# A change to a kernel

A Trainium2 kernel in raw Bass. Each change is traced through the code before it is run; then its result is given, and at the end why.

## The inputs

The reference program's inputs, by name, type and shape:

~~~text
L0_attn_x: float32 [4, 2048, 256]
L0_attn_sin: float32 [1369, 16]
L0_attn_cos: float32 [1369, 16]
L0_attn_w_qkv: float32 [256, 768]
L0_attn_b_qkv: float32 [768]
L0_attn_w_proj: float32 [256, 256]
L0_attn_b_proj: float32 [256]
L0_ffn_w_gate: float32 [704, 256]
L0_ffn_w_up: float32 [704, 256]
L0_ffn_w_down: float32 [256, 704]
~~~

## The kernel

This version passes the check below. Parts that the changes do not touch are left out, as marked.

~~~python
from contextlib import ExitStack
import concourse.bass as bass
from concourse import mybir
F32 = mybir.dt.float32
BF16 = mybir.dt.bfloat16
I32 = mybir.dt.int32
ALU = mybir.AluOpType
ACT = mybir.ActivationFunctionType
AX = mybir.AxisListType
P = 128
B, N, C = 4, 2048, 256
H, DH = 16, 16
HALF = DH // 2
G = B * H
ROPE = 1369
PRE = N - ROPE
FF = 704
FH = FF // 2
BLK = 16
CT = C // P
CHUNK = 512
CHUNKS = N // CHUNK
NCH = B * CHUNKS
KT = N // P
TILES = B * KT
SCALE = 0.25
EPS = 1e-5
PARTS = 3
STACK = 6 * DH
ROWS = STACK + PARTS
UNROLL = 4
FK = [(0, 128), (128, 128), (256, FH - 256)]
BELOW = 1.0 + 2.0 ** -22
ROUND = 1.5 * 2.0 ** 22
EXPONENT = 0x7F800000
TILES_S = KT * CHUNKS
S_BANKS, T_BANKS, O_BANK = 4, 3, 7
AHEAD = 4
RING = []
for _i in range(TILES_S):
    RING.append(("s", _i, 0))
    if _i == AHEAD - 1:
        RING.append(("m", CHUNKS - 1, -1))
    elif _i % 16 == AHEAD - 1:
        RING.append(("m", _i // 16 - 1, 0))
VAR_STEPS = 6
LN_STEPS = 6
class Turn:
    def __init__(self, eng, i):
        self.eng, self.i, self.products = eng, i, {}
    def __mul__(self, k):
        if k not in self.products:
            self.products[k] = self.eng.snap(self.i * k)
        return self.products[k]
class At:
    def __init__(self, i, c):
        self.i, self.c, self.u = i, c, c % UNROLL
    def times(self, k, plus=0):
        return self.i * (UNROLL * k) + (self.c * k + plus)
    def back(self, steps):
        return At(self.i, self.c - steps)
    def static(self, c):
        return isinstance(self.i, int) and self.c == c
    def quad(self, k, plus=0):
        return self.i * k + (self.c // UNROLL * k + plus)
def wait_after(eng, sem, value):
    if not isinstance(value, int) or value > 0:
        eng.wait_ge(sem, value)
def run_steps(eng, total, stages):
    longest = max(lag for lag, _ in stages)
    first = -(-(longest + UNROLL) // UNROLL) * UNROLL
    last = total // UNROLL * UNROLL
    def straight(s):
        for lag, fn in stages:
            if 0 <= s - lag < total:
                fn(At(0, s - lag))
    if last - first < UNROLL:
        first = last = total + longest
    for s in range(first):
        straight(s)
    if last > first:
        with eng.Fori(0, (last - first) // UNROLL) as register:
            i = Turn(eng, register)
            for u in range(UNROLL):
                for lag, fn in stages:
                    fn(At(i, first + u - lag))
        for s in range(last, total + longest):
            straight(s)
def ring_place(kind, i):
    return next(q for q, (k, j, _) in enumerate(RING) if (k, j) == (kind, i))
def t_bank(i):
    return S_BANKS + (i % T_BANKS if i < TILES_S - 1 else 1)
def before_in_bank(i):
    d = 1
    while t_bank((i - d) % TILES_S) != t_bank(i):
        d += 1
    return d
def each_head(eng, first, fn):
    turns = (G - first) // UNROLL
    for g in range(first):
        fn(At(0, g))
    with eng.Fori(0, turns) as register:
        i = Turn(eng, register)
        for j in range(UNROLL):
            fn(At(i, first + j))
    for g in range(first + turns * UNROLL, G):
        fn(At(0, g))
def layer_kernel(nc, x, xT, sinT, cosT, w_qk, w_v, b_qk, b_v, w_proj, b_proj, w_gate, w_up, w_down, eye, out):
    nc.disable_value_cache = True
    ctx = ExitStack()
    with ctx:
        def sb(name, shape, dt=F32):
            return ctx.enter_context(nc.sbuf_tensor(name, shape, dt))
        def sem(name):
            return ctx.enter_context(nc.semaphore(name))
        qk_dram = nc.dram_tensor("qk_parts", (B, 4, PARTS, 2, 8, HALF, N), BF16, kind="Internal").ap()
        qk_heads = qk_dram.rearrange("b (m k) j s h d t -> (b m) k j s h d t", k=2)
        att_dram = nc.dram_tensor("att", (G, DH + 1, N), F32, kind="Internal").ap()
        inv_dram = nc.dram_tensor("inverse_sums", (G, N), F32, kind="Internal").ap()
        ps = ctx.enter_context(nc.psum_tensor("ps", [P, 8, 512], F32))
        ident = sb("ident", [P, P])
        ident16 = sb("ident16", [P, P], BF16)
        v_all = sb("v_all", [P, B * H * KT * DH])
        wgT = sb("wgT", [P, CT, FF])
        wuT = sb("wuT", [P, CT, FF])
        wdT = sb("wdT", [P, 6, C])
        wp = sb("wp", [P, CT, C])
        bp_bc = sb("bp_bc", [P, C])
        ones = sb("ones", [P, 4])
# ... lines 130 to 132 left out
        def carve():
            at = [0]
            def take(words, pattern=None, dt=F32, **dims):
                a = arena[:, at[0]:at[0] + words]
                at[0] += words
                assert at[0] <= arena_words
                if dt != F32:
                    a = a.bitcast(dt)
                return a.rearrange(pattern, **dims) if pattern else a
            return take
        take = carve()
        q_f = [take(4 * CHUNK, "p (m t) -> p m t", m=4) for _ in range(2)]
# ... lines 145 to 148 left out
        sin_t = take(N)
        xt = [take(CT * CHUNK, "p (c t) -> p c t", c=CT) for _ in range(2)]
        wqk = take(CT * 2 * C, "p (c n) -> p c n", c=CT)
        wv = take(CT * C, "p (c n) -> p c n", c=CT)
        bqk = take(4)
        bv_bc = take(C)
        WB = (6 * C + 6 * C + 2 * FF) // BLK
# ... lines 156 to 170 left out
        sum_t = [take(KT) for _ in range(4)]
        at_r = [take(CT * P, "p (c t) -> p c t", c=CT) for _ in range(4)]
        sm_r = [take(CT * P, "p (c t) -> p c t", c=CT) for _ in range(4)]
        xr_r = [take(C) for _ in range(4)]
        y_r = [take(C) for _ in range(4)]
        x1_r = [take(C) for _ in range(4)]
        xh_r = [take(C) for _ in range(4)]
        xm_r = [take(C) for _ in range(2)]
        xhT_r = [take(C, "p (c t) -> p c t", c=CT) for _ in range(2)]
        y2_r = [take(C) for _ in range(4)]
        o_r = [take(C) for _ in range(4)]
        hT_r = [take(6 * P, "p (k t) -> p k t", k=6) for _ in range(2)]
        bn1, bn2 = (take(24, "p (t s) -> p t s", s=6) for _ in range(2))
        std1, std2, rstd1, rstd2, shift1, shift2, ln_t, ln_d = (take(4) for _ in range(8))
        sum1, sum2, var1, var2 = (take(4) for _ in range(4))
        x_am, x_sc, x_inv = ([take(C // BLK) for _ in range(2)] for _ in range(3))
        h_am, h_sc, h_inv = ([take(FF // BLK) for _ in range(2)] for _ in range(3))
        hh_r = [v_all[:, i * FF:(i + 1) * FF] for i in range(4)]
# ... lines 189 to 210 left out
        xq_step, xr_step, xh_done, xhT_psum, xhT_out = (sem(n) for n in ("xq_step", "xr_step", "xh_done", "xhT_psum", "xhT_out"))
        gu_psum, e_done, h_done = (sem(n) for n in ("gu_psum", "e_done", "h_done"))
        hq_step, hr_step, hq_done, hT_psum, hT_out, dn_psum = (sem(n) for n in (
            "hq_step", "hr_step", "hq_done", "hT_psum", "hT_out", "dn_psum"))
        var1_step, var2_step = sem("var1_step"), sem("var2_step")
        y2_done, y2_step, std2_done, ln2_step, o_done = (sem(n) for n in ("y2_done", "y2_step", "std2_done", "ln2_step", "o_done"))
# ... lines 217 to 219 left out
        LEFT = FF - 5 * P
        block = ctx.enter_context(nc.Block())
        @block.sync
        def _(sp):
# ... lines 224 to 226 left out
            sp.dma_start(wd_n, w_down.rearrange("(r p) f -> p r f", p=P)).then_inc(wffn_in, 16)
            sp.dma_start(ident[:, :], eye).then_inc(ident_in, 16)
            sp.dma_start(wqk, w_qk.rearrange("(c p) n -> p c n", p=P)).then_inc(wa_in, 16)
            sp.dma_start(wv, w_v.rearrange("(c p) n -> p c n", p=P)).then_inc(wa_in, 16)
# ... lines 231 to 239 left out
            def load_x(n):
                wait_after(sp, v_psum, n.times(2, -2))
                sp.dma_start(xt[n.u % 2], xT.rearrange("(c p) t -> p c t", p=P)[:, :, bass.ds(n.times(CHUNK), CHUNK)]
                             ).then_inc(xt_in[n.u % 2], 16)
            def store_parts(n):
                sp.wait_ge(parts_ready, n.times(1, 1))
                for j in range(PARTS):
                    dst = qk_dram[n.quad(1)].rearrange("m j s h d t -> j (s h d) m t")
                    sp.dma_start(dst[j, :, :, n.u * CHUNK:(n.u + 1) * CHUNK], part[n.u % 2][:, j]
                                 ).then_inc(parts_out[n.u % 2], 16)
            run_steps(sp, NCH, [(0, load_x), (3, store_parts)])
            for p in range(2):
                sp.wait_ge(parts_out[p], 16 * PARTS * NCH // 2)
            def load_stack(bm, h8):
                slot = h8 % 4
                for i, j in enumerate((0, 0, 0, 1, 1, 2)):
                    sp.dma_start(qs[slot][DH * i:DH * i + DH, :], qk_heads[bm, 0, j, :, h8]).then_inc(slot_in[slot], 16)
                for i, n in ((0, 3), (3, 2), (5, 1)):
                    sp.dma_start(ks[slot][DH * i:DH * i + DH * n, :], qk_heads[bm, 1, 0:n, :, h8]
                                 ).then_inc(slot_in[slot], 16)
# ... lines 260 to 292 left out
            def load_tile(b, q, c):
                if not isinstance(q, int):
                    sp.wait_ge(y_done, b * KT + q * 4 + (c - 3))
                for ct in range(CT):
                    heads, tokens = slice(ct * 8, ct * 8 + 8), bass.ds(q * (4 * P) + c * P, P)
                    sp.dma_start(at_r[c][:, ct], att_v[b, heads, 0:DH, tokens]).then_inc(c_in[c], 16)
                    sp.dma_start(sm_r[c][:, ct], inv_v[b, heads, tokens].unsqueeze(1).broadcast_to([8, DH, P])
                                 ).then_inc(c_in[c], 16)
                sp.dma_start(xr_r[c], x[bass.ds(b * N + q * (4 * P) + c * P, P), :]).then_inc(c_in[c], 16)
# ... lines 302 to 312 left out
            with sp.Fori(1, B) as b:
                with sp.Fori(0, KT // 4) as q:
                    for c in range(4):
                        load_tile(b, q, c)
        @block.tensor
        def _(pe):
            pe.wait_ge(ident_in, 16)
            pe.wait_ge(w_quant, 2)
            n = 0
            for nat in (wg_n, wu_n):
                for ct in range(CT):
                    for r0, nr in ((0, 4), (4, 2)):
                        wait_after(pe, wt_out, n - 3)
                        for r in range(r0, r0 + nr):
                            rows = min(P, FF - r * P)
                            mm = nc.tensor.transpose(ps[:, n % 4, (r - r0) * P:(r - r0) * P + rows],
                                                     nat[0:rows, r, ct * P:ct * P + P], ident[0:rows, 0:rows])
                        mm.then_inc(wt_psum, 1)
                        n += 1
            for hf in range(2):
                for r in range(CT):
                    wait_after(pe, wt_out, n - 3)
                    for j, (f0, nf) in enumerate(FK):
                        mm = nc.tensor.transpose(ps[0:nf, n % 4, j * P:j * P + P],
                                                 wd_n[:, r, hf * FH + f0:hf * FH + f0 + nf], ident[:, :])
                    mm.then_inc(wt_psum, 1)
                    n += 1
            pe.wait_ge(wt_out, 12)
            pe.wait_ge(wa_in, 64)
            def project(n):
                p = n.u % 2
                pe.wait_ge(xt_in[p], n.quad(32, 16 * (n.u // 2 + 1)))
                for m in range(4):
                    wait_after(pe, qk_out, n.times(4, m - 3))
                    for c in range(CT):
                        mm = nc.tensor.matmul(ps[:, m, :], wqk[:, c, m * P:(m + 1) * P], xt[p][:, c],
                                              start=(c == 0), stop=(c == CT - 1))
                    mm.then_inc(qk_psum, 1)
                for v in range(2):
                    wait_after(pe, v_out, n.times(2, v - 1))
                    for t in range(2):
                        for c in range(CT):
                            mm = nc.tensor.matmul(ps[:, 4 + v, t * C:(t + 1) * C],
                                                  xt[p][:, c, (2 * v + t) * P:(2 * v + t + 1) * P], wv[:, c],
                                                  start=(c == 0), stop=(c == CT - 1))
                    mm.then_inc(v_psum, 1)
            run_steps(pe, NCH, [(0, project)])
            pe.wait_ge(b_const, 2)
            pe.wait_ge(prep, 5)
            pe.wait_ge(qk_out, 4 * NCH)
            pe.wait_ge(v_out, 2 * NCH)
            def ring_free(g, q):
                back = q - S_BANKS
                if g.static(0) and back >= 0 and RING[back][2] < 0:
                    back -= S_BANKS
                if g.static(G):
                    back -= S_BANKS
                if g.static(0) and back < 0:
                    return
                kind, i, head_off = RING[back]
                h = g.back((1 if back < 0 else 0) - head_off)
                if kind == "s":
                    pe.wait_ge(s_done, h.times(TILES_S, i + 1))
                else:
                    pe.wait_ge(mt_out, h.times(CHUNKS, i + 1))
            def s_tile(g, i):
                if i == 0:
                    pe.wait_ge(slot_in[g.u], g.quad(144, 144))
                q = ring_place("s", i)
                ring_free(g, q)
                qt, kc = i // CHUNKS, i % CHUNKS
                nc.tensor.matmul(ps[:, q % S_BANKS, :], qs[g.u][0:STACK, qt * P:(qt + 1) * P],
                                 ks[g.u][0:STACK, kc * CHUNK:(kc + 1) * CHUNK],
                                 start=True, stop=True).then_inc(s_psum, 1)
            def m_tile(g, r):
                pe.wait_ge(m_split, g.times(CHUNKS, r + 1))
                q = ring_place("m", r)
                ring_free(g.back(RING[q][2]), q)
                bank = ps[96:99, q % S_BANKS, :].bitcast(BF16)
                for t in range(4):
                    mm = nc.tensor.transpose(bank[:, t * P:(t + 1) * P], mp[g.u % 2][:, 4 * r + t, 0:PARTS], ident16[:, :])
                mm.then_inc(mt_psum, 1)
            def t_tile(g, kb, qb):
                i = kb * CHUNKS + qb
                if kb == 0:
                    pe.wait_ge(mt_out, g.times(CHUNKS, qb + 1))
                wait_after(pe, p_ready, g.times(TILES_S, i - before_in_bank(i) + 1))
                nc.tensor.matmul(ps[:, t_bank(i), :], ks[g.u][0:ROWS, kb * P:(kb + 1) * P],
                                 qs[g.u][0:ROWS, qb * CHUNK:(qb + 1) * CHUNK],
                                 start=True, stop=True).then_inc(t_psum, 1)
            def pv(g, kb):
                if kb == 0:
                    pe.wait_ge(v_staged, g.times(1, 1))
                    wait_after(pe, o_out, g.times(1))
                pe.wait_ge(p_ready, g.times(TILES_S, CHUNKS * (kb + 1)))
                for qb in range(CHUNKS):
                    mm = nc.tensor.matmul(ps[32 * qb:32 * qb + 32, O_BANK, :], vs[g.u % 2][:, kb, :],
                                          pt[kb % 2][:, qb * CHUNK:(qb + 1) * CHUNK],
                                          start=(kb == 0), stop=(kb == KT - 1))
                mm.then_inc(pv_step, 1)
            def head(g):
                nxt, after = g.back(-1), g.back(-2)
                for kb in range(KT):
                    for qb in range(CHUNKS):
                        t_tile(g, kb, qb)
                        i = kb * CHUNKS + qb + AHEAD
                        if i < TILES_S and not g.static(G - 1):
                            s_tile(nxt, i)
                        elif i >= TILES_S and not g.static(G - 1) and not g.static(G - 2):
                            s_tile(after, i - TILES_S)
                    if kb % 4 == 3 and not g.static(G - 1):
                        m_tile(nxt, kb // 4)
                    if kb:
                        pv(g, kb - 1)
                    elif not g.static(0):
                        pv(g.back(1), KT - 1)
            for kind, i, head_off in RING:
                if kind == "s":
                    s_tile(At(0, 0), i)
                elif not head_off:
                    m_tile(At(0, 0), i)
            for i in range(AHEAD):
                s_tile(At(0, 1), i)
            m_tile(At(0, 0), CHUNKS - 1)
            each_head(pe, 1, head)
            pv(At(0, G - 1), KT - 1)
            pe.wait_ge(wp_in, 32)
            pe.wait_ge(o_out, G)
            pe.wait_ge(s_done, G * TILES_S)
            def proj(n):
                pe.wait_ge(att_n, n.times(1, 1))
                wait_after(pe, y_done, n.times(1))
                for ct in range(CT):
                    mm = nc.tensor.matmul(ps[:, 0, 0:C], at_r[n.u][:, ct], wp[:, ct], start=(ct == 0), stop=(ct == CT - 1))
                mm.then_inc(proj_psum, 1)
            def xT_tile(n):
                pe.wait_ge(xh_done, n.times(1, 1))
                wait_after(pe, hT_out, n.times(2, -4))
                for ct in range(CT):
                    mm = nc.tensor.transpose(ps[:, 1, ct * P:(ct + 1) * P], xh_r[n.u][:, ct * P:(ct + 1) * P], ident[:, :])
                mm.then_inc(xhT_psum, 1)
            def gate_up(n):
                pe.wait_ge(xhT_out, n.times(1, 1))
                for hf in range(2):
                    wait_after(pe, h_done, n.times(2, hf - 1))
                    for ct in range(CT):
                        for w, bank in ((wgT, 2 + 2 * hf), (wuT, 3 + 2 * hf)):
                            mm = nc.tensor.matmul(ps[:, bank, 0:FH], xhT_r[n.u % 2][:, ct], w[:, ct, hf * FH:(hf + 1) * FH],
                                                  start=(ct == 0), stop=(ct == CT - 1))
                    mm.then_inc(gu_psum, 1)
            def hT_tile(n):
                for hf, bank in enumerate((6, 1)):
                    pe.wait_ge(hq_done, n.times(2, hf + 1))
                    wait_after(pe, hT_out, n.times(2, hf - 1))
                    if hf and not (isinstance(n.i, int) and n.c + 2 >= TILES):
                        pe.wait_ge(xhT_out, n.times(1, 3))
                    for j, (f0, nf) in enumerate(FK):
                        mm = nc.tensor.transpose(ps[0:nf, bank, j * P:(j + 1) * P],
                                                 hh_r[n.u][:, hf * FH + f0:hf * FH + f0 + nf], ident[:, :])
                    mm.then_inc(hT_psum, 1)
            def down(n):
                wait_after(pe, y2_done, n.times(1))
                pe.wait_ge(hT_out, n.times(2, 2))
                for k in range(6):
                    nf = FK[k % 3][1]
                    mm = nc.tensor.matmul(ps[:, 7, 0:C], hT_r[n.u % 2][0:nf, k], wdT[0:nf, k],
                                          start=(k == 0), stop=(k == 5))
                mm.then_inc(dn_psum, 1)
            run_steps(pe, TILES, [(7, xT_tile), (2, proj), (9, hT_tile), (7, gate_up), (9, down)])
        @block.scalar
        def _(act):
            n = 0
            for wT in (wgT, wuT):
                for ct in range(CT):
                    for c0, c1 in ((0, 4 * P), (4 * P, FF)):
                        act.wait_ge(wt_psum, n + 1)
                        nc.scalar.activation(wT[:, ct, c0:c1], ps[:, n % 4, 0:c1 - c0], ACT.Copy).then_inc(wt_out, 1)
                        n += 1
            for hf in range(2):
                for r in range(CT):
                    act.wait_ge(wt_psum, n + 1)
                    nc.scalar.activation(wdT[:, 3 * hf:3 * hf + 2, r * P:(r + 1) * P],
                                         ps[:, n % 4, 0:2 * P].rearrange("p (j t) -> p j t", j=2), ACT.Copy)
                    nf = FK[2][1]
                    nc.scalar.activation(wdT[0:nf, 3 * hf + 2, r * P:(r + 1) * P], ps[0:nf, n % 4, 2 * P:3 * P],
                                         ACT.Copy).then_inc(wt_out, 1)
                    n += 1
            act.wait_ge(wa_in, 64)
            act.wait_ge(prep, 4)
            act.wait_ge(wt_out, 12)
            def qk_out_of_psum(n):
                p = n.u % 2
                wait_after(act, t1_done, n.times(1, -1))
                for m in range(4):
                    act.wait_ge(qk_psum, n.times(4, m + 1))
                    nc.scalar.activation(q_f[p][:, m], ps[:, m, :], ACT.Identity, bias=bqk[:, m:m + 1],
                                         scale=1.0 if m % 2 else SCALE).then_inc(qk_out, 1)
                act.wait_ge(qk_out, n.times(4, 4))
                wait_after(act, qr_done, n.times(1, -1))
                for a, b in ((0, 64), (64, 0)):
                    nc.scalar.activation(rot[p][a:a + 64], q_f[p][b:b + 64], ACT.Copy).then_inc(rot_ready, 1)
            run_steps(act, NCH, [(0, qk_out_of_psum)])
            act.sem_inc(o_store[0], 16 * CHUNKS)
            act.sem_inc(o_store[1], 16 * CHUNKS)
            def maxima(g, r):
                bank = ring_place("m", r) % S_BANKS
                act.wait_ge(mt_psum, g.times(CHUNKS, r + 1))
                nc.scalar.activation(qs[g.u][96:99, r * CHUNK:(r + 1) * CHUNK],
                                     ps[96:99, bank, :].bitcast(BF16)[:, 0:CHUNK], ACT.Copy).then_inc(mt_out, 1)
            def out_of_psum(g):
                act.wait_ge(pv_step, g.times(KT, KT))
                act.wait_ge(o_store[g.u % 2], g.quad(32 * CHUNKS, 16 * CHUNKS * (g.u // 2 + 1)))
                nc.scalar.activation(ost[g.u % 2], ps[:, O_BANK, :], ACT.Copy).then_inc(o_out, 1)
            def head(g):
                for kb in range(KT):
                    wait_after(act, pv_step, g.times(KT, kb - 1))
                    for qb in range(CHUNKS):
                        i = kb * CHUNKS + qb
                        act.wait_ge(t_psum, g.times(TILES_S, i + 1))
                        nc.scalar.activation(pt[kb % 2][:, qb * CHUNK:(qb + 1) * CHUNK],
                                             ps[:, t_bank(i), :], ACT.Exp).then_inc(p_ready, 1)
                        if not g.static(0) and kb == 1 and qb == 0:
                            out_of_psum(g.back(1))
                    if kb % 4 == 3 and not g.static(G - 1):
                        maxima(g.back(-1), kb // 4)
            for r in range(CHUNKS):
                maxima(At(0, 0), r)
            each_head(act, 1, head)
            out_of_psum(At(0, G - 1))
            def norm1(n):
                act.wait_ge(ln1_step, n.quad(LN_STEPS, LN_STEPS))
                wait_after(act, y2_done, n.times(1, -3))
                nc.scalar.activation(x1_r[n.u], y_r[n.u], ACT.Identity, bias=shift1[:, n.u:n.u + 1],
                                     scale=rstd1[:, n.u:n.u + 1]).then_inc(x1_done, 1)
            def norm2(n):
                act.wait_ge(ln2_step, n.quad(LN_STEPS, LN_STEPS))
                wait_after(act, out_st[n.u], n.quad(16))
                nc.scalar.activation(o_r[n.u], y2_r[n.u], ACT.Identity, bias=shift2[:, n.u:n.u + 1],
                                     scale=rstd2[:, n.u:n.u + 1]).then_inc(o_done, 1)
            def store_out(n):
                act.wait_ge(o_done, n.times(1, 1))
                act.dma_start(out[bass.ds(n.times(P), P), :], o_r[n.u]).then_inc(out_st[n.u], 16)
            def xT_out(n):
                act.wait_ge(xhT_psum, n.times(1, 1))
                wait_after(act, gu_psum, n.times(2, -2))
                nc.scalar.activation(xhT_r[n.u % 2], ps[:, 1, 0:C].rearrange("p (c t) -> p c t", c=CT),
                                     ACT.Copy).then_inc(xhT_out, 1)
            def hT_out_of_psum(n):
                wait_after(act, dn_psum, n.times(1, -1))
                for hf, bank in enumerate((6, 1)):
                    act.wait_ge(hT_psum, n.times(2, hf + 1))
                    nf = FK[2][1]
                    nc.scalar.activation(hT_r[n.u % 2][:, 3 * hf:3 * hf + 2], ps[:, bank, 0:2 * P]
                                         .rearrange("p (k t) -> p k t", k=2), ACT.Copy)
                    nc.scalar.activation(hT_r[n.u % 2][0:nf, 3 * hf + 2], ps[0:nf, bank, 2 * P:3 * P],
                                         ACT.Copy).then_inc(hT_out, 1)
            def silu(n):
                wait_after(act, h_done, n.times(2, -2))
                for hf in range(2):
                    act.wait_ge(gu_psum, n.times(2, hf + 1))
                    nc.scalar.activation(e_r[n.u % 2][:, hf * FH:(hf + 1) * FH], ps[:, 2 + 2 * hf, 0:FH], ACT.Silu
                                         ).then_inc(e_done, 1)
            def std(n, step, var, sd, done):
                if n.u == 3:
                    act.wait_ge(step, n.quad(VAR_STEPS, VAR_STEPS))
                    nc.scalar.activation(sd, var, ACT.Sqrt).then_inc(done, 1)
            run_steps(act, TILES, [
                (14, norm2), (6, norm1), (7, xT_out), (9, hT_out_of_psum), (7, silu),
                (2, lambda n: std(n, var1_step, var1, std1, std1_done)),
                (10, lambda n: std(n, var2_step, var2, std2, std2_done)), (14, store_out)])
            for c in range(4):
                act.wait_ge(out_st[c], 16 * TILES // 4)
        @block.vector
        def _(dve):
            def quantise(jobs):
                def v(a):
                    return a.rearrange("p (b e) -> p b e", e=BLK)
                def bc(a, blocks):
                    return a.unsqueeze(2).broadcast_to([P, blocks, BLK])
                for k in range(1, 9):
                    for x, xn, m, am, sc, inv, step, at, blocks in jobs:
                        if k > 1:
                            dve.wait_ge(step, at({3: 1, 4: 2}.get(k, k - 1)))
                        if k == 1:
                            ins = nc.vector.tensor_reduce(am, v(x), AX.X, ALU.max, apply_absolute_value=True)
                        elif k == 2:
                            ins = nc.vector.tensor_scalar(inv, am, BELOW / 6.0, 1e-12 * BELOW, ALU.mult, ALU.max)
                        elif k == 3:
                            ins = nc.vector.tensor_scalar(sc, am, 1.0 / 6.0, 1e-12, ALU.mult, ALU.max)
                        elif k == 4:
                            ins = nc.vector.reciprocal(inv, inv)
                        elif k == 5:
                            ins = nc.vector.tensor_tensor(v(xn), v(x), bc(inv, blocks), ALU.mult)
                        elif k == 6:
                            ins = nc.vector.tensor_scalar(m.bitcast(I32), xn.bitcast(I32), EXPONENT, None, ALU.bitwise_and)
                        elif k == 7:
                            ins = nc.vector.tensor_scalar(m, m, 1.0, ROUND, ALU.max, ALU.mult)
                        else:
                            ins = nc.vector.tensor_tensor(xn, xn, m, ALU.add)
                        ins.then_inc(step, 1)
            dve.wait_ge(w_pad, 1)
            dve.wait_ge(wffn_in, 80)
            quantise([(w_nat, w_xn, w_m, w_am, w_sc, w_inv, w_step, lambda k: k, WB)])
            dve.wait_ge(w_step, 8)
            nc.vector.tensor_tensor(w_xn, w_xn, w_m, ALU.subtract).then_inc(w_quant, 1)
# ... lines 618 to 622 left out
            dve.wait_ge(tab_in, 64)
            nc.vector.tensor_scalar(sin_t[0:64, PRE:N], sin_t[0:64, PRE:N], -1.0, None, ALU.mult).then_inc(prep, 1)
            dve.wait_ge(wa_in, 64)
            nc.vector.tensor_scalar(bqk[:, 0:4:2], bqk[:, 0:4:2], SCALE, None, ALU.mult).then_inc(prep, 1)
            dve.wait_ge(ident_in, 16)
            nc.vector.tensor_copy(ident16[:, :], ident[:, :]).then_inc(prep, 1)
            dve.wait_ge(prep, 5)
            def times_cos(n):
                p = n.u % 2
                dve.wait_ge(qk_out, n.times(4, 4))
                wait_after(dve, parts_ready, n.times(1, -1))
                nc.vector.tensor_tensor(rop[p], q_f[p], cos_t[:, n.u * CHUNK:(n.u + 1) * CHUNK].unsqueeze(1)
                                        .broadcast_to([P, 4, CHUNK]), ALU.mult).then_inc(t1_done, 1)
            def rope_and_first_part(n):
                p = n.u % 2
                dve.wait_ge(rotsin, n.times(1, 1))
                dve.wait_ge(t1_done, n.times(1, 1))
                nc.vector.tensor_tensor(rop[p], rop[p], rot[p], ALU.add).then_inc(qr_done, 1)
                dve.wait_ge(qr_done, n.times(1, 1))
                wait_after(dve, parts_out[p], n.quad(32 * PARTS, 16 * PARTS * (n.u // 2)))
                nc.vector.tensor_copy(part[p][:, 0], rop[p]).then_inc(p1_done, 1)
            def other_parts(n):
                p = n.u % 2
                dve.wait_ge(r1_done, n.times(1, 1))
                nc.vector.tensor_copy(part[p][:, 1], rop[p]).then_inc(p2_done, 1)
                dve.wait_ge(p2_done, n.times(1, 1))
                nc.vector.tensor_tensor(part[p][:, 2], rop[p], part[p][:, 1], ALU.subtract).then_inc(parts_ready, 1)
            def v_out_of_psum(n):
                for v in range(2):
                    dve.wait_ge(v_psum, n.times(2, v + 1))
                    k0 = n.u * 4 + 2 * v
                    base = n.quad(H * KT * DH)
                    dst = v_all[:, bass.ds(base, H * KT * DH)].rearrange("p (h t d) -> p t h d", h=H, t=KT)
                    nc.vector.tensor_tensor(dst[:, k0:k0 + 2], ps[:, 4 + v, :].rearrange("p (t h d) -> p t h d", t=2, h=H),
                                            bv_bc.rearrange("p (h d) -> p h d", h=H).unsqueeze(1)
                                            .broadcast_to([P, 2, H, DH]), ALU.add).then_inc(v_out, 1)
            run_steps(dve, NCH, [(2, other_parts), (0, times_cos), (0, v_out_of_psum), (1, rope_and_first_part)])
            def maxima(g):
                for i in range(TILES_S):
                    qt, kc = i // CHUNKS, i % CHUNKS
                    dve.wait_ge(s_psum, g.times(TILES_S, i + 1))
                    nc.vector.tensor_reduce(mx[g.u % 2][:, qt, kc:kc + 1], ps[:, ring_place("s", i) % S_BANKS, :], AX.X,
                                            ALU.max).then_inc(s_done, 1)
                    if i % 16 == 15:
                        dve.wait_ge(s_done, g.times(TILES_S, i + 1))
                        r = i // 16
                        nc.vector.tensor_reduce(nm[g.u % 2][:, 4 * r:4 * r + 4], mx[g.u % 2][:, 4 * r:4 * r + 4], AX.X,
                                                ALU.max, negate=True).then_inc(neg_max, 1)
                    if i == 47 and not (isinstance(g.i, int) and g.c < 3):
                        invert_sums(g.back(3))
            def invert_sums(g):
                dve.wait_ge(sum_in[g.u], g.quad(16, 16))
                nc.vector.reciprocal(sum_t[g.u], sum_t[g.u]).then_inc(inverted, 1)
            each_head(dve, 3, maxima)
            for g in range(G - 3, G):
                invert_sums(At(0, g))
            dve.wait_ge(pv_step, G * KT)
            dve.wait_ge(o_out, G)
            def variance(n, bn, sums, var, in_bn, step):
                if n.u != 3:
                    return
                at = lambda k: n.quad(VAR_STEPS, k)
                dve.wait_ge(in_bn, n.times(1, 1))
                nc.vector.tensor_tensor(ln_d, bn[:, :, 1], bn[:, :, 4], ALU.subtract).then_inc(step, 1)
# ... lines 687 to 694 left out
            def inverse_std(n, sums, var, sd, r, shift, done, step, used):
                if n.u != 3:
                    return
                at = lambda k: n.quad(LN_STEPS, k)
                def link(k, ins):
                    ins.then_inc(step, 1)
                    dve.wait_ge(step, at(k))
                dve.wait_ge(done, n.quad(1, 1))
                wait_after(dve, used, n.times(1, -3))
                link(1, nc.vector.reciprocal(sd, sd))
                link(2, nc.vector.tensor_tensor(ln_t, sd, sd, ALU.mult))
                link(3, nc.vector.tensor_tensor(ln_t, ln_t, var, ALU.mult))
                link(4, nc.vector.tensor_scalar(ln_t, ln_t, -0.5, 1.5, ALU.mult, ALU.add))
                link(5, nc.vector.tensor_tensor(r, sd, ln_t, ALU.mult))
                nc.vector.scalar_tensor_tensor(out=shift, in0=sums, scalar=-0.5, in1=r,
                                               op0=ALU.mult, op1=ALU.mult).then_inc(step, 1)
            def residual1(n):
                dve.wait_ge(proj_psum, n.times(1, 1))
                dve.wait_ge(xb_done, n.times(1, 1))
                wait_after(dve, x1_done, n.times(1, -3))
                nc.vector.tensor_tensor(y_r[n.u], ps[:, 0, 0:C], xr_r[n.u], ALU.add).then_inc(y_done, 1)
                dve.wait_ge(y_done, n.times(1, 1))
                nc.vector.bn_stats(bn1[:, n.u], y_r[n.u]).then_inc(y_step, 1)
                variance(n, bn1, sum1, var1, y_step, var1_step)
            def residual2(n):
                dve.wait_ge(dn_psum, n.times(1, 1))
                wait_after(dve, o_done, n.times(1, -3))
                nc.vector.tensor_tensor(y2_r[n.u], ps[:, 7, 0:C], x1_r[n.u], ALU.add).then_inc(y2_done, 1)
                dve.wait_ge(y2_done, n.times(1, 1))
                nc.vector.bn_stats(bn2[:, n.u], y2_r[n.u]).then_inc(y2_step, 1)
                variance(n, bn2, sum2, var2, y2_step, var2_step)
            def job_x(n):
                p = n.u % 2
                dve.wait_ge(x1_done, n.times(1, 1))
                wait_after(dve, xhT_psum, n.times(1, -3))
                wait_after(dve, xh_done, n.times(1, -1))
                return (x1_r[n.u], xh_r[n.u], xm_r[p], x_am[p], x_sc[p], x_inv[p], xq_step, lambda k: n.times(8, k), C // BLK)
            def job_h(n):
                p = n.u % 2
                wait_after(dve, hq_done, n.times(2, -2))
                dve.wait_ge(h_done, n.times(2, 2))
                return (hh_r[n.u], hh_r[n.u], hm_r[p], h_am[p], h_sc[p], h_inv[p], hq_step, lambda k: n.times(8, k), FF // BLK)
            def quantise_xh(n):
                quantise([job_x(n)] + ([job_h(n.back(2))] if n.c >= 2 else []))
            def quantise_last_h(n):
                if n.static(TILES - 2) or n.static(TILES - 1):
                    quantise([job_h(n)])
            def silu_up(n):
                wait_after(dve, hT_psum, n.times(2, -6))
                for hf in range(2):
                    cols = slice(hf * FH, (hf + 1) * FH)
                    dve.wait_ge(e_done, n.times(2, hf + 1))
                    nc.vector.tensor_tensor(hh_r[n.u][:, cols], ps[:, 3 + 2 * hf, 0:FH], e_r[n.u % 2][:, cols],
                                            ALU.mult).then_inc(h_done, 1)
            run_steps(dve, TILES, [
                (3, lambda n: inverse_std(n, sum1, var1, std1, rstd1, shift1, std1_done, ln1_step, x1_done)),
                (11, lambda n: inverse_std(n, sum2, var2, std2, rstd2, shift2, std2_done, ln2_step, o_done)),
                (10, residual2), (2, residual1), (6, quantise_xh), (8, quantise_last_h), (7, silu_up)])
        @block.gpsimd
        def _(pool):
            nc.gpsimd.memset(wg_n[LEFT:P, 5, :], 0.0)
            nc.gpsimd.memset(wu_n[LEFT:P, 5, :], 0.0).then_inc(w_pad, 1)
            pool.wait_ge(prep, 4)
            def times_sin(n):
                p = n.u % 2
                pool.wait_ge(rot_ready, n.times(2, 2))
                nc.gpsimd.tensor_tensor(rot[p], rot[p], sin_t[:, n.u * CHUNK:(n.u + 1) * CHUNK].unsqueeze(1)
                                        .broadcast_to([P, 4, CHUNK]), ALU.mult).then_inc(rotsin, 1)
            def less_first_part(n):
                p = n.u % 2
                pool.wait_ge(p1_done, n.times(1, 1))
                nc.gpsimd.tensor_tensor(rop[p], rop[p], part[p][:, 0], ALU.subtract).then_inc(r1_done, 1)
            run_steps(pool, NCH, [(0, times_sin), (1, less_first_part)])
            pool.wait_ge(parts_ready, NCH)
            for p in range(2):
                pool.wait_ge(parts_out[p], 16 * PARTS * NCH // 2)
            for s in range(4):
                mm = nc.gpsimd.memset(ks[s][96:99, :], 1.0)
            mm.then_inc(b_const, 1)
            pool.wait_ge(b_const, 1)
            nc.gpsimd.memset(ones[:, :], 1.0)
            for p in range(2):
                nc.gpsimd.memset(vs[p][:, :, DH + 1:], 0.0)
                mm = nc.gpsimd.memset(vs[p][:, :, DH:DH + 1], 1.0)
            mm.then_inc(b_const, 1)
            pool.wait_ge(v_out, 2 * NCH)
            pool.wait_ge(b_const, 2)
            def stage_v(g):
                nc.gpsimd.tensor_copy(vs[g.u % 2][:, :, 0:DH], v_all[:, bass.ds(g.times(KT * DH), KT * DH)]
                                      .rearrange("p (t d) -> p t d", t=KT)).then_inc(v_staged, 1)
            def split_maxima(g):
                for r in range(CHUNKS):
                    at = lambda k: g.times(3 * CHUNKS, 3 * r + k)
                    p, q = g.u % 2, slice(4 * r, 4 * r + 4)
                    pool.wait_ge(neg_max, g.times(CHUNKS, r + 1))
# ... lines 790 to 801 left out
            def normalise(n):
                pool.wait_ge(c_in[n.u], n.quad(80, 80))
                nc.gpsimd.tensor_tensor(at_r[n.u], at_r[n.u], sm_r[n.u], ALU.mult).then_inc(att_n, 1)
                nc.gpsimd.tensor_tensor(xr_r[n.u], xr_r[n.u], bp_bc[:, :], ALU.add).then_inc(xb_done, 1)
            def rounded(t, m, sc, step, at, done, blocks):
                v = t.rearrange("p (b e) -> p b e", e=BLK)
                nc.gpsimd.tensor_tensor(t, t, m, ALU.subtract).then_inc(step, 1)
                pool.wait_ge(step, at)
                nc.gpsimd.tensor_tensor(v, v, sc.unsqueeze(2).broadcast_to([P, blocks, BLK]), ALU.mult).then_inc(done, 1)
            def round_x(n):
                pool.wait_ge(xq_step, n.times(8, 8))
                rounded(xh_r[n.u], xm_r[n.u % 2], x_sc[n.u % 2], xr_step, n.times(1, 1), xh_done, C // BLK)
            def round_h(n):
                p, nb = n.u % 2, FH // BLK
                for hf in range(2):
                    cols = slice(hf * FH, (hf + 1) * FH)
                    pool.wait_ge(hq_step, n.times(8, 8))
                    rounded(hh_r[n.u][:, cols], hm_r[p][:, cols], h_sc[p][:, hf * nb:(hf + 1) * nb], hr_step,
                            n.times(2, hf + 1), hq_done, nb)
            run_steps(pool, TILES, [(1, normalise), (6, round_x), (8, round_h)])
def kernel(**inputs):
    import numpy as np
# ... lines 824 to 827 left out
    def halves_first(t):
        rows = t.shape[0]
        return t.reshape(rows, 2, 2, 8, 2, HALF).transpose(0, 2, 1, 4, 3, 5).reshape(rows, 2 * C)
    arrays = {
        "x": x.reshape(B * N, C),
# ... lines 833 to 836 left out
        "w_v": w[:, 2 * C:],
        "b_qk": halves_first(b[None, 0:2 * C]).reshape(4, P).T,
        "b_v": b[2 * C:],
        "w_proj": a["attn_w_proj"],
# ... lines 841 to 848 left out
    args = [nc.dram_tensor(f"in_{k}", v.shape, mybir.dt.from_np(v.dtype), kind="ExternalInput").ap()
            for k, v in arrays.items()]
    out = nc.dram_tensor("out", (B * N, C), F32, kind="ExternalOutput").ap()
    layer_kernel(nc, *args, out)
    r = run_bass_kernel_spmd(nc, [{f"in_{k}": v for k, v in arrays.items()}], core_ids=[0])
    return r.results[0]["out"].reshape(B, N, C)
~~~

## The check

Each version is built for the chip and then run in the instruction-level simulator with its race detector on. The run must end, and the outputs must be finite and agree with the reference within bounds. A version can fail by a data race, a semaphore race, a deadlock, NaN or inf, wrong values, a read of memory that it has not written, or a refusal by the build. The simulator fills memory that was never written with NaN and refuses most reads of bytes that still belong to an earlier tile.

## Change 1, to the kernel above

~~~diff
--- before.py
+++ after.py
@@ -30,6 +30,7 @@
 ROWS = STACK + PARTS
 UNROLL = 4
 FK = [(0, 128), (128, 128), (256, FH - 256)]
+FULL, LESS = (0, 1, 3, 4), (2, 5)
 BELOW = 1.0 + 2.0 ** -22
 ROUND = 1.5 * 2.0 ** 22
 EXPONENT = 0x7F800000
@@ -445,12 +446,33 @@
                 for ct in range(CT):
                     mm = nc.tensor.matmul(ps[:, 0, 0:C], at_r[n.u][:, ct], wp[:, ct], start=(ct == 0), stop=(ct == CT - 1))
                 mm.then_inc(proj_psum, 1)
-            def xT_tile(n):
-                pe.wait_ge(xh_done, n.times(1, 1))
-                wait_after(pe, hT_out, n.times(2, -4))
-                for ct in range(CT):
-                    mm = nc.tensor.transpose(ps[:, 1, ct * P:(ct + 1) * P], xh_r[n.u][:, ct * P:(ct + 1) * P], ident[:, :])
+            def h_transpose(n, k, bank, j):
+                nf = FK[k % 3][1]
+                f0 = k // 3 * FH + FK[k % 3][0]
+                return nc.tensor.transpose(ps[0:nf, bank, j * P:(j + 1) * P], hh_r[n.u][:, f0:f0 + nf], ident[:, :])
+            def transpose(x_n, h_n, n):
+                if h_n:
+                    pe.wait_ge(hq_done, h_n.times(2, 2))
+                    wait_after(pe, hT_out, h_n.times(1))
+                    for j, k in enumerate(FULL):
+                        mm = h_transpose(h_n, k, 6, j)
+                    mm.then_inc(hT_psum, 1)
+                if x_n:
+                    pe.wait_ge(xh_done, x_n.times(1, 1))
+                wait_after(pe, xhT_out, n.times(1) if x_n else TILES)
+                if h_n:
+                    for j, k in enumerate(LESS):
+                        mm = h_transpose(h_n, k, 1, j)
+                if x_n:
+                    for ct in range(CT):
+                        mm = nc.tensor.transpose(ps[:, 1, C + ct * P:C + (ct + 1) * P],
+                                                 xh_r[x_n.u][:, ct * P:(ct + 1) * P], ident[:, :])
                 mm.then_inc(xhT_psum, 1)
+            def transpose_xh(n):
+                transpose(n, n.back(2) if n.c >= 2 else None, n)
+            def transpose_last_h(n):
+                if n.static(TILES - 2) or n.static(TILES - 1):
+                    transpose(None, n, n.back(-2))
             def gate_up(n):
                 pe.wait_ge(xhT_out, n.times(1, 1))
                 for hf in range(2):
@@ -460,25 +482,15 @@
                             mm = nc.tensor.matmul(ps[:, bank, 0:FH], xhT_r[n.u % 2][:, ct], w[:, ct, hf * FH:(hf + 1) * FH],
                                                   start=(ct == 0), stop=(ct == CT - 1))
                     mm.then_inc(gu_psum, 1)
-            def hT_tile(n):
-                for hf, bank in enumerate((6, 1)):
-                    pe.wait_ge(hq_done, n.times(2, hf + 1))
-                    wait_after(pe, hT_out, n.times(2, hf - 1))
-                    if hf and not (isinstance(n.i, int) and n.c + 2 >= TILES):
-                        pe.wait_ge(xhT_out, n.times(1, 3))
-                    for j, (f0, nf) in enumerate(FK):
-                        mm = nc.tensor.transpose(ps[0:nf, bank, j * P:(j + 1) * P],
-                                                 hh_r[n.u][:, hf * FH + f0:hf * FH + f0 + nf], ident[:, :])
-                    mm.then_inc(hT_psum, 1)
             def down(n):
                 wait_after(pe, y2_done, n.times(1))
-                pe.wait_ge(hT_out, n.times(2, 2))
-                for k in range(6):
+                pe.wait_ge(hT_out, n.times(1, 1))
+                for j, k in enumerate(FULL + LESS):
                     nf = FK[k % 3][1]
-                    mm = nc.tensor.matmul(ps[:, 7, 0:C], hT_r[n.u % 2][0:nf, k], wdT[0:nf, k],
-                                          start=(k == 0), stop=(k == 5))
+                    mm = nc.tensor.matmul(ps[:, 7, 0:C], hT_r[n.u % 2][0:nf, j], wdT[0:nf, k],
+                                          start=(j == 0), stop=(j == 5))
                 mm.then_inc(dn_psum, 1)
-            run_steps(pe, TILES, [(7, xT_tile), (2, proj), (9, hT_tile), (7, gate_up), (9, down)])
+            run_steps(pe, TILES, [(7, transpose_xh), (9, transpose_last_h), (2, proj), (7, gate_up), (9, down)])
         @block.scalar
         def _(act):
             n = 0
@@ -555,17 +567,16 @@
             def xT_out(n):
                 act.wait_ge(xhT_psum, n.times(1, 1))
                 wait_after(act, gu_psum, n.times(2, -2))
-                nc.scalar.activation(xhT_r[n.u % 2], ps[:, 1, 0:C].rearrange("p (c t) -> p c t", c=CT),
+                nc.scalar.activation(xhT_r[n.u % 2], ps[:, 1, C:2 * C].rearrange("p (c t) -> p c t", c=CT),
                                      ACT.Copy).then_inc(xhT_out, 1)
             def hT_out_of_psum(n):
                 wait_after(act, dn_psum, n.times(1, -1))
-                for hf, bank in enumerate((6, 1)):
-                    act.wait_ge(hT_psum, n.times(2, hf + 1))
-                    nf = FK[2][1]
-                    nc.scalar.activation(hT_r[n.u % 2][:, 3 * hf:3 * hf + 2], ps[:, bank, 0:2 * P]
-                                         .rearrange("p (k t) -> p k t", k=2), ACT.Copy)
-                    nc.scalar.activation(hT_r[n.u % 2][0:nf, 3 * hf + 2], ps[0:nf, bank, 2 * P:3 * P],
-                                         ACT.Copy).then_inc(hT_out, 1)
+                act.wait_ge(hT_psum, n.times(1, 1))
+                nc.scalar.activation(hT_r[n.u % 2][:, 0:4], ps[:, 6, :].rearrange("p (k t) -> p k t", k=4), ACT.Copy)
+                act.wait_ge(xhT_psum, n.times(1, 3))
+                nf = FK[2][1]
+                nc.scalar.activation(hT_r[n.u % 2][0:nf, 4:6], ps[0:nf, 1, 0:2 * P].rearrange("p (k t) -> p k t", k=2),
+                                     ACT.Copy).then_inc(hT_out, 1)
             def silu(n):
                 wait_after(act, h_done, n.times(2, -2))
                 for hf in range(2):
@@ -577,7 +588,7 @@
                     act.wait_ge(step, n.quad(VAR_STEPS, VAR_STEPS))
                     nc.scalar.activation(sd, var, ACT.Sqrt).then_inc(done, 1)
             run_steps(act, TILES, [
-                (14, norm2), (6, norm1), (7, xT_out), (9, hT_out_of_psum), (7, silu),
+                (6, norm1), (7, xT_out), (9, hT_out_of_psum), (14, norm2), (7, silu),
                 (2, lambda n: std(n, var1_step, var1, std1, std1_done)),
                 (10, lambda n: std(n, var2_step, var2, std2, std2_done)), (14, store_out)])
             for c in range(4):
@@ -656,7 +667,7 @@
                     nc.vector.tensor_tensor(dst[:, k0:k0 + 2], ps[:, 4 + v, :].rearrange("p (t h d) -> p t h d", t=2, h=H),
                                             bv_bc.rearrange("p (h d) -> p h d", h=H).unsqueeze(1)
                                             .broadcast_to([P, 2, H, DH]), ALU.add).then_inc(v_out, 1)
-            run_steps(dve, NCH, [(2, other_parts), (0, times_cos), (0, v_out_of_psum), (1, rope_and_first_part)])
+            run_steps(dve, NCH, [(1, rope_and_first_part), (2, other_parts), (0, times_cos), (0, v_out_of_psum)])
             def maxima(g):
                 for i in range(TILES_S):
                     qt, kc = i // CHUNKS, i % CHUNKS
@@ -740,7 +751,7 @@
                 if n.static(TILES - 2) or n.static(TILES - 1):
                     quantise([job_h(n)])
             def silu_up(n):
-                wait_after(dve, hT_psum, n.times(2, -6))
+                wait_after(dve, xhT_psum, n.times(1, -1))
                 for hf in range(2):
                     cols = slice(hf * FH, (hf + 1) * FH)
                     dve.wait_ge(e_done, n.times(2, hf + 1))
@@ -749,7 +760,7 @@
             run_steps(dve, TILES, [
                 (3, lambda n: inverse_std(n, sum1, var1, std1, rstd1, shift1, std1_done, ln1_step, x1_done)),
                 (11, lambda n: inverse_std(n, sum2, var2, std2, rstd2, shift2, std2_done, ln2_step, o_done)),
-                (10, residual2), (2, residual1), (6, quantise_xh), (8, quantise_last_h), (7, silu_up)])
+                (6, quantise_xh), (8, quantise_last_h), (2, residual1), (10, residual2), (7, silu_up)])
         @block.gpsimd
         def _(pool):
             nc.gpsimd.memset(wg_n[LEFT:P, 5, :], 0.0)
~~~

### Trace

1. Hunks in order.
 - Adds FULL=(0,1,3,4), LESS=(2,5), the chunk order for the h transposes.
 - PE: xT_tile and hT_tile merge into transpose(x_n, h_n, n). Bank 6 takes four full chunks. Bank 1 takes LESS in columns 0:256 and xh in 256:512. hT_psum and xhT_psum rise once per call.
 - PE down: waits hT_out at n+1 and walks FULL+LESS.
 - PE stage list: transpose_xh (7), transpose_last_h (9), proj, gate_up, down.
 - ACT: xT_out reads bank 1 C:2C. hT_out_of_psum makes two copies, waits xhT_psum n+3 and increments hT_out once. norm2 moves behind hT_out_of_psum.
 - DVE front phase: rope_and_first_part and other_parts swap order.
 - DVE: silu_up waits xhT_psum n-1 instead of hT_psum. In the tail list quantise_xh and quantise_last_h move ahead of residual1 and residual2.

2. Shapes. FH=352, so FK sizes are 128, 128, 96. FULL gives 4*128=512 fp32 columns, exactly bank 6. LESS has nf=96 and f0=256 or 608, ending at 352 and 704. The copy `ps[0:nf, 1, 0:2 * P]` has 96 rows, matching. hT_r slots 0..3 hold chunks 0,1,3,4 and slots 4,5 hold 2,5; down pairs slot j with `wdT[0:nf, k]`, nf from k. These are the same products summed in another order. start at j=0 and stop at j=5 span all six. The operands are SBUF inputs to TensorE and PSUM inputs to ScalarE with SBUF outputs, which are legal.

3. Can bank 1 be overwritten or touched by two engines at once? Call n=5 handles h_n=3. It waits hT_out>=3 (h tiles 0..2 copied, so LESS of tile 2 has left bank 1) and xhT_out>=5 (xh of tile 4 copied). ACT reads LESS of tile 3 after xhT_psum>=6, which is raised by the last transpose of call 5; call 6 waits hT_out>=4 before touching either bank. Matmuls complete in order on PE, so one increment on the last covers the group. Calls 0 and 1 have no h and wait only xhT_out. For h=62, n.back(-2) is 64: it waits `xhT_out` 64 and raises xhT_psum to 65, which is what ACT wants (62+3). For h=63 the number is 66. Bank 1 is guarded throughout.

4. Are hh_r slots safe? silu_up(n) overwrites the slot of tile n-4, transposed by call n-2, where xhT_psum reaches n-1. The wait is n-1, so it is covered. xh_r: job_x waits xhT_psum n-3, which call n-4 provides.

5. hT_r: ACT waits dn_psum>=n-1, so down(n-2) has read the slot. down waits hT_out>=n+1, raised by ACT's second copy of tile n. The first copy has no increment of its own, but ScalarE is strict FIFO, and the earlier version likewise signalled only its second copy. The Trainium skill page on PSUM says engine-attached updates fire on completion of that instruction; a later one on the same FIFO queue is the evidence for the first.

6. DVE front phase. At step s the order is rope(s-1), other_parts(s-2), times_cos(s), v_out(s). rope(1) at s=2 needs rotsin>=2, from Pool step 1, which needs rot_ready 4 from ACT tile 1. ACT tile 1 needs qk_psum 8, qr_done unguarded at 0, and t1_done>=0. None needs other_parts(0). times_cos(2) needs parts_ready>=1, given by other_parts(0) just above. rope(n) waits parts_out for tile n-2, whose parts_ready comes at DVE step n, one step before rope(n). SP's store of tile n-2 sits behind load_x(n+1), needing v_psum 2n, and that needs v_out only through tile n-2, already issued. The front phase advances in this order.

7. New PE order. At step s, transpose_xh(s-7) needs hq_done for tile s-9, fed by DVE and Pool step s-1, and hT_out for tile s-10 at ACT step s-1. That ACT stage needs xhT_psum>=s-7, from PE step s-1. gate_up(s-7) needs xT_out at ACT step s, behind norm1(s-6). This makes norm1's waits matter.

8. New DVE tail order: `(6, quantise_xh), (8, quantise_last_h), (2, residual1), (10, residual2)`. Does anything in quantise_xh need a result of residual2 of the same step? job_x has `dve.wait_ge(x1_done, n.times(1, 1))`. The only increment of x1_done is norm1's. norm1 has `wait_after(act, y2_done, n.times(1, -3))`, protecting x1_r[n.u], which residual2(n-4) still reads. y2_done is incremented only in residual2.

9. Numbers. For n=0..3 norm1's value is -3..0, so wait_after emits nothing. For n=4 it is y2_done>=1, i.e. residual2(0). quantise_xh(4) runs at DVE step 4+6=10. residual2(0) runs at step 0+10=10 also. DVE has longest lag 11, so first=16 and step 10 is straight code, laid out in list order. In that order DVE first meets x1_done>=5 for quantise_xh(4). ACT norm1(4) at its step 10 waits y2_done>=1. residual2(0) lies behind the DVE wait in the same instruction stream.

10. Could y2_done reach 1 or x1_done reach 5 otherwise? inverse_std(…, lag 3/11) touches neither. DVE step 9 has residual2(-1), which does not exist. norm1 increments once per tile, so tiles 0..3 give 4. No other stage fires them. Before the change residual2 stood first, so y2_done became 1 ahead of the wait on x1_done. Thus the two engines hold each other: DVE on x1_done 5, ACT on y2_done 1.

11. Do steps before 10 run, so that this is the first fault? inverse_std(3) for ln1 at DVE step 6 needs std1_done from ACT step 5, which needs var1_step from residual1(3) at DVE step 5. x1 tiles 0..3 follow. DVE step 9 does quantise_xh(3) and the job for h tile 1, needing h_done 4 from silu_up(1) at step 8. PE call n=2 at step 9 needs hq_done 2 from step 8. down(0) at PE step 9 needs hT_out 1, from ACT step 9; its xhT_psum>=3 comes from call 2 at PE step 9, earlier in the list than down. All is met, so the run reaches step 10 on every schedule.

12. Weighing. The bank 1 sharing is the boldest access and is closed by hT_out and xhT_out waits. The reordered DVE list closes a cycle through norm1's wait that no schedule can avoid, at tile 4 of the final phase. No race is met ahead of it. The forecast is a run that stops with DVE and ACT waiting on each other.

Verdict before the run: it deadlocks (chance of passing: 3 in 100).

### Result

The version deadlocked.

~~~text
DeadlockException: Deadlock detected!
simulate(): machine quiescent with 18 timeline(s) still parked — deadlock:
  core 0 I-11958: parked on SemWait { wait: SyncWait { sync_type: semaphore, id: 188, ant_name: Some("y2_done"), wait_mode: sem_ge_imm, wait_value: Some(1), wait_reg: None }, receive_overhead_ns: 8 }
  core 0 I-15574: parked on SemWait { wait: SyncWait { sync_type: semaphore, id: 171, ant_name: Some("x1_done"), wait_mode: sem_ge_imm, wait_value: Some(5), wait_reg: None }, receive_overhead_ns: 11 }
  core 0 I-17871: parked on SemWait { wait: SyncWait { sync_type: semaphore, id: 172, ant_name: Some("xq_step"), wait_mode: sem_ge_imm, wait_value: Some(40), wait_reg: None }, receive_overhead_ns: 35 }
[cut]
~~~

## Trying a fix

Steps 9 and 10 found it: `y2_done` 1 is norm1(4), `x1_done` 5 is quantise_xh(4). residual2 must precede quantise_xh. The moved norm2 repeats the slip at step 14: norm1(8) needs residual2(4), which needs `o_done` 1 from norm2(0) behind norm1; norm2 must lead.

~~~diff
--- before.py
+++ after.py
@@ -589,5 +589,5 @@
                     nc.scalar.activation(sd, var, ACT.Sqrt).then_inc(done, 1)
             run_steps(act, TILES, [
-                (6, norm1), (7, xT_out), (9, hT_out_of_psum), (14, norm2), (7, silu),
+                (14, norm2), (6, norm1), (7, xT_out), (9, hT_out_of_psum), (7, silu),
                 (2, lambda n: std(n, var1_step, var1, std1, std1_done)),
                 (10, lambda n: std(n, var2_step, var2, std2, std2_done)), (14, store_out)])
@@ -761,5 +761,5 @@
                 (3, lambda n: inverse_std(n, sum1, var1, std1, rstd1, shift1, std1_done, ln1_step, x1_done)),
                 (11, lambda n: inverse_std(n, sum2, var2, std2, rstd2, shift2, std2_done, ln2_step, o_done)),
-                (6, quantise_xh), (8, quantise_last_h), (2, residual1), (10, residual2), (7, silu_up)])
+                (10, residual2), (6, quantise_xh), (8, quantise_last_h), (2, residual1), (7, silu_up)])
         @block.gpsimd
         def _(pool):
~~~

At step s, norm2(s-14) frees residual2(s-10), which frees norm1(s-6), which frees quantise_xh(s-6). norm2 needs only inverse_std, first on VectorE, and the previous standard deviation; residual2 needs the down product of step s-1. The merged transposes and residual1 behind quantise_xh need nothing later. The shared bank 1 and the uncounted first copy into hT_r now run far beyond the old stop, so a hidden race is the remaining risk, judged small. Chance of passing: 88 in 100.

The patched version passed the check.

The run confirms that both cycles are absent in the simulator; it was not run on a chip. The patch cures the deadlock and adds no wait. It gives up two moves, `norm2` behind `hT_out_of_psum` and `residual2` behind `quantise_xh`; the merged transposes stay. No run tested the `norm2` hunk alone, so the second cycle rests on the code. "norm2 needs only inverse_std" is false: from tile 4 on it also waits `out_st[n.u]`, met by `store_out` of the tile four before, issued four steps earlier.

## Why change 1 failed

The rule comes from the code: a wait in a stream blocks every later instruction of that stream. Before the change, `norm2` stood ahead of `norm1` and `residual2` ahead of `quantise_xh`, so each increment came before the wait that leads back to it.

A chip would hang too (not run); the Trainium skill page on debugging hangs names unsatisfiable semaphore waits as a cause.

The trace in hindsight. The forecast before the first run was right. Steps 8 to 10 decided it.

Step 1 is false: "hT_psum and xhT_psum rise once per call". Calls 0 and 1 have no h tile, so hT_psum rises 64 times and xhT_psum 66 times. Its "swap order" for the DVE front phase is also incomplete: `rope_and_first_part` moves from last to first, ahead of `times_cos` and `v_out_of_psum` too, which step 6 has right.

Step 3 is false in "wait only xhT_out": calls 0 and 1 also wait xh_done, and for call 0 the xhT_out value is 0, so `wait_after` emits nothing. The finding on bank 1 stands.

Step 10 is false: "inverse_std(…, lag 3/11) touches neither". The lag 3 instance waits x1_done, 4 for n=7, at that same step 10; it increments neither, and `norm1(3)` meets it, so the finding stands.

Step 11 rests on `variance`, partly left out, for var1_step. The result settles that ACT reached `norm1(4)` and that the front phase ended. Step 1 lists the move of `norm2`, but no step follows it to the `o_done` wait of `residual2`. The patched version, with the bank 1 sharing unchanged, supports steps 3 to 5 in the simulator only.

To carry over. When stages are reordered within one engine's step list, take each wait on another engine's semaphore and check that the increment it needs does not depend, directly or through further engines, on an increment that now stands later in the waiting engine's own stream, also at the first tile where a guard such as `n.times(1, -3)` becomes positive.
